# A change to a kernel

A Trainium2 kernel in raw Bass. Each change is traced through the code before it is run; then its result is given, and at the end why.

## The inputs

The reference program's inputs, by name, type and shape:

~~~text
x: float32 [8, 112, 512]
ctx_2048: float32 [8, 375, 512]
L0_attn_W_K: float32 [16, 128, 512]
L0_attn_W_Q: float32 [16, 128, 512]
L0_attn_W_V: float32 [16, 128, 512]
L0_attn_W_O: float32 [512, 2048]
L0_xattn_Wq: float32 [512, 512]
L0_xattn_Wk: float32 [512, 512]
L0_xattn_Wv: float32 [512, 512]
L0_ffn_gate_w: float32 [8, 512]
L0_ffn_expert_gate: float32 [8, 352, 512]
L0_ffn_expert_up: float32 [8, 352, 512]
L0_ffn_expert_down: float32 [8, 512, 352]
L0_ffn_shared_gate: float32 [704, 512]
L0_ffn_shared_up: float32 [704, 512]
L0_ffn_shared_down: float32 [512, 704]
~~~

## The kernel

This version passes the check below. Parts that the changes do not touch are left out, as marked.

~~~python
from contextlib import ExitStack
import concourse.bass as bass
from concourse import mybir
F32 = mybir.dt.float32
F32R = mybir.dt.float32r
U32 = mybir.dt.uint32
ALU = mybir.AluOpType
ACT = mybir.ActivationFunctionType
X = mybir.AxisListType.X
NB, T, D, NT = 8, 112, 512, 896
HT = NT // 2
KC = 4
NH, DH = 16, 128
M, MC, MS = 375, 3, 125
XH = 16
VW = 34
NE, NI, NCH = 8, 352, 28
class Queue:
    def __init__(self, name, sem):
        self.name, self.sem, self.n, self.ops, self.met = name, sem, 0, [], {}
    def needs(self, *tokens):
        for t in tokens:
# ... lines 23 to 28 left out
            if self.met.get(key, 0) < value:
                self.met[key] = value
                self.ops.append(("wait", sem, value))
    def __call__(self, fn, *tokens, inc=True):
        self.needs(*tokens)
        if inc:
            self.n += 1
            self.ops.append(("do", fn, self.sem))
# ... lines 37 to 39 left out
    def load(self, fn, lane, *tokens):
        self.needs(*tokens)
        lane[2] += 16
        self.ops.append(("dma", fn, lane[1]))
        return (lane[0], lane[1], lane[2])
    def last(self):
        return (self.name, self.sem, self.n) if self.n else None
# ... lines 47 to 54 left out
            else:
                a(eng).then_inc(b, 1)
def decoder_layer(nc, x_d, ctx_d, wqk_d, wv_d, wo_d, wqx_d, wkv_d, gw_d, moe_d, ident_d, mask_d, iota_d, out_d):
# ... lines 58 to 64 stand in the diff
                n *= s
            t = nc.alloc_sbuf_tensor_at(name, shape, dt, offset=place[0])
            place[0] += n + 31 & ~31
            assert place[0] <= top, (name, place[0], top)
            return t
# ... lines 70 to 72 left out
        pe, act, dve, pool, sp = (queue(n) for n in ("pe", "act", "dve", "pool", "sp"))
        def lane(name):
            return [name, stack.enter_context(nc.semaphore("d_" + name)), 0]
        def mm(out, w, m, start, stop, *needs, inc=False):
            return pe(lambda e: e.matmul(out, w, m, start=start, stop=stop), *needs, inc=inc)
        def mm3(out, w, m, first, last, *needs, inc=False):
            mm(out, w[0], m[0], first, False, *needs)
            mm(out, w[1], m[0], False, False)
            return mm(out, w[0], m[1], False, last, inc=inc)
        def tr(out, in_, idn, *needs, inc=False):
            return pe(lambda e: e.transpose(out, in_, idn), *needs, inc=inc)
        def copy_act(out, in_, *needs):
            return act(lambda e: e.activation(out, in_, ACT.Copy), *needs)
        def copy_dve(out, in_, *needs):
            return dve(lambda e: e.tensor_copy(out, in_), *needs)
        def tt(q, out, a, b, op, *needs):
            return q(lambda e: e.tensor_tensor(out, a, b, op), *needs)
        def split(out, src, *needs, lo=None):
            th = copy_act(out[0], src, *needs)
            return tt(lo or dve, out[1], src, out[0].bitcast(F32), ALU.subtract, th)
        def pair(name, shape):
            return sb(name + "_hi", shape, F32R), sb(name + "_lo", shape, F32R)
# ... lines 95 to 156 stand in the diff
        pj_free, s_free, tb_free = [None] * 4, [None] * 2, [None] * 2
        n_pj = [0]
        def pj_next():
# ... lines 160 to 169 left out
        def prep_wv(p, free):
            nonlocal wv_stage
            t = sp.load(lambda e: e.dma_start(wv_f[:, :, :], wv_d[p]), l_wv, wv_stage)
            wv_stage = split(at(wv, slice(None)), wv_f[:, :, :], t, free, lo=pool)
            return wv_stage
        def prep_wo(p, free):
            nonlocal wo_stage
            t = sp.load(lambda e: e.dma_start(wo_f[:, :, :], wo_d[p]), l_wo, wo_stage)
            wo_stage = split(at(wo, slice(None)), wo_f[:, :, :], t, free, lo=pool)
            return wo_stage
        t_wqk = [None] * NH
# ... lines 181 to 213 stand in the diff
                    for k in range(KC):
# ... lines 215 to 225 stand in the diff
        t_pt_pe = [None, None]
        def scores(h):
            q = qk[h % 2]
# ... lines 229 to 240 stand in the diff
                for c in range(4):
                    t_sm[g] = act(lambda e, g=g, c=c: e.activation(
                        pp[g][:, c, :], sm[g][:, c, :], ACT.Exp, bias=nm[g][:, c:c + 1], scale=ISQ,
# ... lines 244 to 249 left out
        t_pt = [None, None]
        def transpose_p(h):
            for g in range(2):
                for c in range(4):
# ... lines 254 to 286 stand in the diff
        normalise(0)
        for h in range(NH):
            if h + 1 < NH:
                project_qk(h + 1)
            if h + 2 < NH:
# ... lines 292 to 396 stand in the diff
            for k in range(KC):
                t = mm3(KB[i][0:MS, :], at(ctx[j], slice(None), k, slice(None)),
                        at(wkv, slice(None), k, hf, slice(None)), k == 0, k == KC - 1,
                        t_ctx[b, m], t_wkv, kb_free[i], inc=k == KC - 1)
            ctx_use[j] = t
            r = turn(n_row, 2)
            src = KB[i][0:MS, 0:256]
            t_sq, t_r = rms(r, src, MS, t)
# ... lines 405 to 424 stand in the diff
            row = kn[r][0:R, :].rearrange("p (h d) -> p h d", d=16)
            twice = row.unsqueeze(2).to_broadcast([R, XH, 2, 16])
            o = kk[r][0:R, :, :, :]
            if m == "q":
                hi, lo, first = o[:, :, 0:2, :], o[:, :, 2:4, :], o[:, :, 0, :]
            else:
                o = o.rearrange("p h (a c) d -> p h a c d", c=2)
                hi, lo, first = o[:, :, :, 0, :], o[:, :, :, 1, :], kk[r][0:R, :, 0, :]
            t = copy_dve(hi, twice, t, kk_free[r])
            first2 = first.bitcast(F32).unsqueeze(2).to_broadcast([R, XH, 2, 16])
            t = tt(dve, lo, twice, first2, ALU.subtract, t)
# ... lines 436 to 441 stand in the diff
                i = turn(n_tx, 2)
                for g in range(4):
                    tp = tr(TX[i][:, g * R:(g + 1) * R], s[:, 4 * c + g, :], ident[0:R, 0:R], t, tx_free[i], inc=g == 3)
                src = TX[i][:, 0:4 * R].rearrange("p (g t) -> p g t", g=4)
# ... lines 446 to 464 stand in the diff
                    t = mm(SX[i][0:MS, c * 2 * T:(c + 1) * 2 * T], kT[u % 2][:, 2 * q + c, m * MS:(m + 1) * MS],
                           qT[u % 2][:, 2 * q + c, :, :], True, True, t_kT[u], t_qT[u], sx_free[i], inc=c == 1)
                if m == MC - 1 and q == 3:
                    kT_free[u % 2] = qT_free[u % 2] = t
                e, p = turn(n_ee, 2), turn(n_ep, 6)
                t = act(lambda en, e=e, i=i: en.activation(ee[e][:, :], SX[i][0:MS, 0:4 * T], ACT.Exp, scale=0.25),
# ... lines 471 to 479 stand in the diff
                for m in range(MC):
                    p, t = probs[u, q, m]
                    w = vb[u % 2][:, m, 4 * q + c, :]
                    o = AB[0:VW, c * T:(c + 1) * T]
                    mm(o, w, ep[p][0][:, c * T:(c + 1) * T], m == 0, False, t, t_vb[u], t_one, ab_free)
                    t = mm(o, w, ep[p][1][:, c * T:(c + 1) * T], False, m == MC - 1, inc=c == 3)
                    if c == 3:
# ... lines 487 to 496 stand in the diff
            i, t = outs.pop((u, q))
            j = turn(n_tx, 2)
            for c in range(4):
                tp = tr(TX[j][0:T, c * VW:(c + 1) * VW], oo[i][:, c * T:(c + 1) * T], ident[0:VW, 0:VW], t,
# ... lines 501 to 503 left out
            t0 = dve(lambda e: e.reciprocal(zc[:, :], o[:, :, 32]), tp, t_zz)
            t1 = dve(lambda e: e.tensor_reduce(zz[:, :, :], o[:, :, 0:32].rearrange("p c (a d) -> p c d a", a=2),
                                               X, ALU.add), tp, t_zz)
# ... lines 507 to 523 stand in the diff
                        at(gw, slice(None), k, slice(None)), k == 0, k == KC - 1, t_xT3[b], t_gw, kb_free[i],
                        inc=k == KC - 1)
            l = KB[i][0:T, 0:NE]
# ... lines 527 to 537 left out
            t = dve(lambda e: e.tensor_scalar(w2[:, :], mx8[:, 0:2], r1[:, 3:4], None, ALU.mult), t)
            ta = dve(lambda e: e.tensor_scalar(cm0[:, :], iot[:, :], ixf[:, 0:1], w2[:, 0:1], ALU.is_equal, ALU.mult),
                     t, t0, t_iot)
# ... lines 541 to 621 stand in the diff
        t_cmc = copy_dve(cmc[:, :, :], comb[:, :, :], done_b)
        for e_ in range(NE):
            for n in range(2):
                i = turn(n_gu, 4)
                for c in range(4):
                    b = 4 * n + c
                    t = mm(GU[i][:, c * T:(c + 1) * T], cmc[:, b, e_:e_ + 1].to_broadcast([T, 128]), ident[0:T, 0:T],
                           True, True, t_cmc, gu_free[i], inc=c == 3)
                gu_free[i] = t_bc = copy_act(bc[:, e_, n * HT:(n + 1) * HT], GU[i][:, 0:HT], t)
# ... lines 631 to 651 stand in the diff
                for k in range(KC):
                    o = k * 256 + a * 128
                    t = mm3(GU[i[a]][:, 0:HT], at(w, slice(None), slice(o, o + 128)),
# ... lines 655 to 667 left out
                tm = tt(dve, hh[j][r:z, :], hh[j][r:z, :], bc[r:z, x_, n * HT:(n + 1) * HT], ALU.mult, t, t_bcs)
                r = z
            t = [t, dve.last()]
# ... lines 671 to 677 stand in the diff
                        at(w, slice(None), slice(1024, 1536)), c == 0, c == NCH - 1, t_hs[s], ac_free[b], inc=True)
                if c == NCH - 1:
                    y = b % 2
                    bb = 4 * n + b
                    ac_free[b] = tt(dve, yo[y][:, :], xs[:, bb, :], AC[b][0:T, :], ALU.add, t, yo_free[y])
# ... lines 683 to 696 stand in the diff
            block.gpsimd(pool.play)
            block.scalar(act.play)
            block.vector(dve.play)
            block.tensor(pe.play)
def kernel(x, ctx_2048, L0_attn_W_K, L0_attn_W_Q, L0_attn_W_V, L0_attn_W_O, L0_xattn_Wq, L0_xattn_Wk, L0_xattn_Wv,
# ... lines 702 to 706 left out
    def c(a):
        return np.ascontiguousarray(a)
# ... lines 709 to 713 left out
    wk, wq, wv = (np.asarray(a) for a in (L0_attn_W_K, L0_attn_W_Q, L0_attn_W_V))
    wqk = inner(np.concatenate([wq, wk], axis=1))
    wvp = inner(wv.reshape(NH // 2, 2 * DH, D))
    wo = np.asarray(L0_attn_W_O).T.reshape(NH // 2, 2, DH, D).transpose(0, 2, 1, 3)
    ctx = inner(np.asarray(ctx_2048).reshape(NB, MC, MS, D))
    wcat = np.concatenate([np.asarray(L0_xattn_Wk), np.asarray(L0_xattn_Wv)], axis=0)
    wcat = wcat.reshape(2, XH, 16, 2, D).transpose(0, 3, 1, 2, 4).reshape(2 * 512, D)
    wkv = inner(wcat).reshape(128, KC * 1024)
    wqx = inner(L0_xattn_Wq).reshape(128, KC * D)
    gw = inner(L0_ffn_gate_w)
# ... lines 724 to 730 left out
    dn[n:n + 2 * NI] = np.asarray(L0_ffn_shared_down).T
    upc = inner(up.reshape(2, NCH, 128, D).transpose(1, 0, 2, 3).reshape(NCH, 256, D)).reshape(NCH, 128, KC * 256)
# ... lines 733 to 739 stand in the diff
    }
    nc = bacc.Bacc("TRN2", target_bir_lowering=False, num_devices=1)
# ... lines 742 to 746 left out
~~~

## The check

Each version is built for the chip and then run in the instruction-level simulator with its race detector on. The run must end, and the outputs must be finite and agree with the reference within bounds. A version can fail by a data race, a semaphore race, a deadlock, NaN or inf, wrong values, a read of memory that it has not written, or a refusal by the build. The simulator fills memory that was never written with NaN and refuses most reads of bytes that still belong to an earlier tile.

## Change 1, to the kernel above

~~~diff
--- before.py
+++ after.py
@@ -58,7 +58,7 @@
     stack = ExitStack()
     with stack:
         place = [nc.sbuf_base + 63 & ~63]
-        top = nc.sbuf_usable_end
+        top = nc.sbuf_usable_end & ~31
         def sb(name, shape, dt):
             n = 4
             for s in shape[1:]:
@@ -95,62 +95,76 @@
         def at(p, *idx):
             return p[0].__getitem__(idx), p[1].__getitem__(idx)
         ident = sb("ident", [128, 128], F32)
-        mask = sb("mask", [T, T], F32)
         xs = sb("xs", [T, NB, D], F32)
         xT = pair("xT", [128, KC, NT])
-        st = sb("st", [T, NB, 6], F32)
-        mv = sb("mv", [T, NB, 2], F32)
-        ve = sb("ve", [T, NB], F32)
-        rstd = sb("rstd", [T, NB], F32)
-        half = sb("half", [128, 16], F32)
-        xn = [sb(f"xn{i}", [T, D], F32) for i in range(2)]
+        st = sb("st", [128, NB, 6], F32)
+        mv = sb("mv", [128, NB, 2], F32)
+        ve = sb("ve", [128, NB], F32)
+        rstd = sb("rstd", [128, NB], F32)
+        rt = [sb(f"rt{i}", [128, 16], F32) for i in range(2)]
+        epsc = sb("epsc", [128, 2], F32)
+        xn = [sb("xn0", [128, D], F32)]
         base = place[0]
-        t_half = pool(lambda e: e.memset(half[:, :], -0.5))
-        l_x = [lane("x0"), lane("x1")]
-        l_c = lane("const")
-        t_x = []
-        for i in range(2):
-            t_x.append(sp.load(lambda e, i=i: e.dma_start(
-                xs[:, 4 * i:4 * i + 4, :], x_d[4 * i:4 * i + 4].rearrange("b t d -> t b d")), l_x[i]))
-        t_id = sp.load(lambda e: e.dma_start(ident[:, :], ident_d), l_c)
-        t_id = sp.load(lambda e: e.dma_start(mask[:, :], mask_d), l_c)
+        act(lambda e: e.preload_act_table_set("natural_log_exp_and_others"), inc=False)
+        def rsqrt_start(y, v, t, *free):
+            t = act(lambda e: e.activation(y, v, ACT.Ln), t, *free)
+            return act(lambda e: e.activation(y, y, ACT.Exp, scale=-0.5), t)
+        def rsqrt_end(y, v, tmp, t, *free):
+            t = dve(lambda e: e.scalar_tensor_tensor(tmp, y, -0.5, y, ALU.mult, ALU.mult), t, *free)
+            t = tt(dve, tmp, tmp, v, ALU.mult, t)
+            return dve(lambda e: e.scalar_tensor_tensor(y, tmp, 1.5, y, ALU.add, ALU.mult), t)
+        rt_free = [None, None]
+        n_rt = [0]
+        xn_use = [2]
         xn_free = [None, None]
         n_xn = [0]
-        def ln_stats(bs, *needs):
-            a, z = bs[0], bs[-1] + 1
-            for b in bs:
-                t = dve(lambda e, b=b: e.bn_stats(st[:, b, :], xs[:, b, :]), *needs)
-                t = dve(lambda e, b=b: e.bn_aggr(mv[:, b, :], st[:, b, :]), t)
-            t = dve(lambda e: e.tensor_scalar(ve[:, a:z], mv[:, a:z, 1], 1e-5, None, ALU.add), t)
-            return tt(pool, rstd[:, a:z], ve[:, a:z], half[0:T, 0:z - a], ALU.pow, t, t_half)
-        def ln_apply(b, t_rstd, bank, free, x_free):
-            i = n_xn[0] % 2
+        def ln_stats(rows, j, R, *needs):
+            t = dve(lambda e: e.bn_stats(st[0:R, j, :], rows), *needs)
+            t = dve(lambda e: e.bn_aggr(mv[0:R, j, :], st[0:R, j, :]), t)
+            t = dve(lambda e: e.tensor_scalar(ve[0:R, j:j + 1], mv[0:R, j, 1:2], 1e-5, None, ALU.add), t)
+            return rsqrt_start(rstd[0:R, j:j + 1], ve[0:R, j:j + 1], t)
+        def ln_apply(rows, j, R, t_rstd, bank, free, x_free, at0):
+            i, r = n_xn[0] % xn_use[0], n_rt[0] % 2
             n_xn[0] += 1
-            t = dve(lambda e: e.tensor_scalar(xn[i][:, :], xs[:, b, :], mv[:, b, 0:1], rstd[:, b:b + 1],
-                                              ALU.subtract, ALU.mult), t_rstd, xn_free[i])
+            n_rt[0] += 1
+            t = rt_free[r] = rsqrt_end(rstd[0:R, j:j + 1], ve[0:R, j:j + 1], rt[r][0:R, 0:1], t_rstd, rt_free[r])
+            t = dve(lambda e: e.tensor_scalar(xn[i][0:R, :], rows, mv[0:R, j, 0:1], rstd[0:R, j:j + 1],
+                                              ALU.subtract, ALU.mult), t, xn_free[i])
             for k in range(KC):
-                tp = tr(bank[:, k * T:(k + 1) * T], xn[i][:, k * 128:(k + 1) * 128], ident[0:T, 0:T],
+                tp = tr(bank[:, k * R:(k + 1) * R], xn[i][0:R, k * 128:(k + 1) * 128], ident[0:R, 0:R],
                         t, t_id, free, inc=k == KC - 1)
             xn_free[i] = tp
-            return split(at(xT, slice(None), slice(None), slice(b * T, (b + 1) * T)),
-                         bank[:, 0:KC * T].rearrange("p (k t) -> p k t", k=KC), tp, x_free)
+            return split(at(xT, slice(None), slice(None), slice(at0, at0 + R)),
+                         bank[:, 0:KC * R].rearrange("p (k t) -> p k t", k=KC), tp, x_free)
+        NA = 7
+        xa = sb("xa", [128, NA, D], F32)
+        mask = sb("mask", [T, T], F32)
+        xn.append(sb("xn1", [128, D], F32))
         wqk_f = [sb(f"wqk_f{i}", [128, KC, 256], F32) for i in range(2)]
         wqk = [pair(f"wqk{i}", [128, KC, 256]) for i in range(2)]
         wv_f = sb("wv_f", [128, KC, 256], F32)
         wv = pair("wv", [128, KC, 256])
         wo_f = sb("wo_f", [128, 2, D], F32)
         wo = pair("wo", [128, 2, D])
-        qk = [pair(f"qk{i}", [128, 2, NT]) for i in range(2)]
-        vv = pair("vv", [T, NB, 256])
+        qk = [sb(f"qk{i}", [128, 2, NT], F32) for i in range(2)]
+        vv = [sb(f"vv{i}", [T, NB, 256], F32) for i in range(2)]
         sm = [sb(f"sm{i}", [T, 4, T], F32) for i in range(2)]
         pp = [sb(f"pp{i}", [T, 4, T], F32) for i in range(2)]
-        pt = [pair(f"pt{i}", [T, 4 * T]) for i in range(2)]
+        pt = [sb(f"pt{i}", [T, 4 * T], F32) for i in range(2)]
         zT = pair("zT", [128, 2, NT])
         nm = [sb(f"nm{i}", [T, 4], F32) for i in range(2)]
         rs = [sb(f"rs{i}", [T, 4], F32) for i in range(2)]
         rc = [sb(f"rc{i}", [T, 4], F32) for i in range(2)]
+        end_a = place[0]
+        ctx = [pair(f"ctx{i}", [128, KC, MS]) for i in range(2)]
+        start_p = place[0]
+        assert start_p <= top - 32768
+        place[0] = top - 32768
+        wkv = pair("wkv", [128, KC, 2, D])
+        l_x = [lane(f"x{i}") for i in range(NA)]
+        l_c, l_m = lane("ident"), lane("mask")
         l_wqk = [lane("wqk0"), lane("wqk1")]
-        l_wv, l_wo = lane("wv"), lane("wo")
+        l_wv, l_wo, l_wx = lane("wv"), lane("wo"), lane("wx")
         wqk_stage = [None, None]
         wv_stage = wo_stage = None
         PJ, SB_, TB = banks[0:4], banks[4:6], banks[6:8]
@@ -181,33 +195,46 @@
         t_pj = [None] * NH
         t_qk = [None] * NH
         t_sc = [None] * NH
+        t_x = []
+        for j in range(4):
+            t_x.append(sp.load(lambda e, j=j: e.dma_start(xa[:, j, :], x_d[j]), l_x[j]))
+            if j == 0:
+                t_id = sp.load(lambda e: e.dma_start(ident[:, :], ident_d), l_c)
+        t_xT = [None] * NA
+        t_rs = {}
+        def norm_first(j):
+            tb_free[j % 2] = t_xT[j] = ln_apply(xa[:, j, :], j, 128, t_rs[j], TB[j % 2], tb_free[j % 2], None, 128 * j)
         t_wqk[0] = prep_wqk(0, None)
+        for j in range(4, NA):
+            t_x.append(sp.load(lambda e, j=j: e.dma_start(xa[:, j, :], x_d[j]), l_x[j]))
         t_wvp = prep_wv(0, None)
+        for j in range(NA):
+            t_rs[j] = ln_stats(xa[:, j, :], j, 128, t_x[j])
+            if j >= 1:
+                norm_first(j - 1)
+        norm_first(NA - 1)
+        t_mask = sp.load(lambda e: e.dma_start(mask[:, :], mask_d), l_m)
         t_wqk[1] = prep_wqk(1, None)
         t_wop = prep_wo(0, None)
-        t_xT = [None] * NB
-        for g in range(2):
-            bs = list(range(4 * g, 4 * g + 4))
-            t = ln_stats(bs, t_x[g])
-            for b in bs:
-                tb_free[b % 2] = t_xT[b] = ln_apply(b, t, TB[b % 2], tb_free[b % 2], None)
         def project_qk(h):
             w = wqk[h % 2]
+            t_done = []
             for n in range(2):
                 for j in range(2):
                     i = pj_next()
                     for k in range(KC):
                         t = mm3(PJ[i][:, 0:HT], at(w, slice(None), k, slice(j * 128, j * 128 + 128)),
                                 at(xT, slice(None), k, slice(n * HT, n * HT + HT)), k == 0, k == KC - 1,
-                                t_wqk[h], t_xT[4 * n + 3], pj_free[i], inc=k == KC - 1)
-                    pj_free[i] = split(at(qk[h % 2], slice(None), j, slice(n * HT, n * HT + HT)),
-                                       PJ[i][:, 0:HT], t, t_sc[h - 2] if h >= 2 else None)
+                                t_wqk[h], t_xT[3 * n + 3], pj_free[i], inc=k == KC - 1)
+                    f = copy_act if j else copy_dve
+                    pj_free[i] = f(qk[h % 2][:, j, n * HT:n * HT + HT], PJ[i][:, 0:HT], t, t_sc[h - 2] if h >= 2 else None)
+                    t_done.append(pj_free[i])
             t_pj[h] = t
-            t_qk[h] = pj_free[i]
+            t_qk[h] = t_done
         t_av = [None] * NH
-        t_v = None
+        t_v = [None] * (NH // 2)
         def project_v(p):
-            nonlocal t_v
+            t_done = []
             for b in range(0, NB, 2):
                 i = pj_next()
                 for c in range(2):
@@ -215,11 +242,12 @@
                         t = mm3(PJ[i][0:T, c * 256:c * 256 + 256],
                                 at(xT, slice(None), k, slice((b + c) * T, (b + c + 1) * T)),
                                 at(wv, slice(None), k, slice(None)), k == 0, k == KC - 1,
-                                t_wvp, t_xT[b + c], pj_free[i], inc=k == KC - 1)
-                pj_free[i] = split(at(vv, slice(None), slice(b, b + 2), slice(None)),
-                                   PJ[i][0:T, :].rearrange("p (c n) -> p c n", c=2), t,
-                                   t_av[2 * p - 1] if p else None)
-            t_v = pj_free[i]
+                                t_wvp, t_xT, pj_free[i], inc=k == KC - 1)
+                f = copy_act if b % 4 else copy_dve
+                pj_free[i] = f(vv[p % 2][:, b:b + 2, :], PJ[i][0:T, :].rearrange("p (c n) -> p c n", c=2), t,
+                               t_av[2 * p - 3] if p >= 2 else None)
+                t_done.append(pj_free[i])
+            t_v[p] = t_done
             return t
         t_sm = [None, None]
         t_pn = [None, None]
@@ -229,12 +257,11 @@
             for g in range(2):
                 for c in range(4):
                     b = 4 * g + c
-                    t = mm3(SB_[g][0:T, c * T:(c + 1) * T], at(q, slice(None), 0, slice(b * T, (b + 1) * T)),
-                            at(q, slice(None), 1, slice(b * T, (b + 1) * T)), True, True,
-                            t_qk[h], s_free[g], inc=c == 3)
+                    t = mm(SB_[g][0:T, c * T:(c + 1) * T], q[:, 0, b * T:(b + 1) * T], q[:, 1, b * T:(b + 1) * T],
+                           True, True, t_qk[h], s_free[g], inc=c == 3)
                 t_sc[h] = t
                 t = tt(dve, sm[g][:, :, :], SB_[g][0:T, 0:4 * T].rearrange("p (c t) -> p c t", c=4),
-                       mask[:, :].unsqueeze(1).to_broadcast([T, 4, T]), ALU.add, t, t_id, t_sm[g])
+                       mask[:, :].unsqueeze(1).to_broadcast([T, 4, T]), ALU.add, t, t_mask, t_sm[g])
                 s_free[g] = t
                 t = dve(lambda e, g=g: e.tensor_reduce(nm[g][:, :], sm[g][:, :, :], X, ALU.max, negate=True), t)
                 t = dve(lambda e, g=g: e.tensor_scalar(nm[g][:, :], nm[g][:, :], ISQ, None, ALU.mult), t)
@@ -254,33 +281,40 @@
                     t = tr(TB[g][0:T, c * T:(c + 1) * T], pp[g][:, c, :], ident[0:T, 0:T], t_pn[g], tb_free[g],
                            inc=c == 3)
                 t_pt_pe[g] = t
-                tb_free[g] = t_pt[g] = split(at(pt[g], slice(None), slice(None)), TB[g][0:T, 0:4 * T], t,
-                                             t_av[h - 1] if h else None)
+                f = copy_act if g else copy_dve
+                tb_free[g] = t_pt[g] = f(pt[g][:, :], TB[g][0:T, 0:4 * T], t, t_av[h - 1] if h else None)
         t_wo_pe = None
         t_z = None
         def weighted_v(h):
             nonlocal t_z
             o = (h % 2) * 128
+            t_done = [t_z]
             for g in range(2):
                 i = pj_next()
                 for c in range(4):
-                    b = 4 * g + c
-                    t = mm3(PJ[i][:, c * T:(c + 1) * T], at(vv, slice(None), b, slice(o, o + 128)),
-                            at(pt[g], slice(None), slice(c * T, (c + 1) * T)), True, True,
-                            t_pt[g], t_v, pj_free[i], inc=c == 3)
+                    t = mm(PJ[i][:, c * T:(c + 1) * T], vv[h // 2 % 2][:, 4 * g + c, o:o + 128],
+                           pt[g][:, c * T:(c + 1) * T], True, True, t_pt[g], t_v[h // 2], pj_free[i], inc=c == 3)
                 pj_free[i] = split(at(zT, slice(None), h % 2, slice(g * HT, g * HT + HT)), PJ[i][:, 0:HT], t, t_wo_pe)
             t_av[h] = t
             t_z = pj_free[i]
-        t_res = [t_x[0]] * 4 + [t_x[1]] * 4
+        t_res = list(t_x)
         def project_o(p):
             nonlocal t_wo_pe
-            for b in range(NB):
+            for j in range(NA):
                 i = pj_next()
                 for c in range(2):
-                    t = mm3(PJ[i][0:T, :], at(zT, slice(None), c, slice(b * T, (b + 1) * T)),
+                    t = mm3(PJ[i][:, :], at(zT, slice(None), c, slice(j * 128, (j + 1) * 128)),
                             at(wo, slice(None), c, slice(None)), c == 0, c == 1, t_z, t_wop, pj_free[i], inc=c == 1)
-                pj_free[i] = t_res[b] = tt(dve, xs[:, b, :], xs[:, b, :], PJ[i][0:T, :], ALU.add, t, t_res[b])
+                pj_free[i] = t_res[j] = tt(dve, xa[:, j, :], xa[:, j, :], PJ[i][:, :], ALU.add, t, t_res[j])
             t_wo_pe = t
+        t_wkv = []
+        def prep_wkv(k, stage):
+            t = sp.load(lambda e: e.dma_start(wv_f[:, :, :].rearrange("p a n -> p (a n)"),
+                                              wkv_d[:, k * 1024:(k + 1) * 1024]), l_wx, stage)
+            t_wkv.append(split(at(wkv, slice(None), k), wv_f[:, :, :].rearrange("p (a b) n -> p a (b n)", a=2),
+                               t, lo=pool))
+        l_cx = [lane("cx0"), lane("cx1")]
+        t_ctx = {}
         project_qk(0)
         t_vpe = project_v(0)
         scores(0)
@@ -292,105 +326,132 @@
                 t_wqk[h + 2] = prep_wqk(h + 2, t_pj[h])
             if h % 2 == 0 and h + 2 < NH:
                 t_wvp = prep_wv(h // 2 + 1, t_vpe)
+            if h >= 13:
+                prep_wkv(h - 13, t_wkv[-1] if t_wkv else wv_stage)
             transpose_p(h)
             if h + 1 < NH:
                 scores(h + 1)
             weighted_v(h)
             if h + 1 < NH:
                 normalise(h + 1)
+            if h == NH - 1:
+                prep_wkv(3, t_wkv[-1])
+                for m in range(2):
+                    f = wo_f[:, :, :].rearrange("p a n -> p (a n)")[:, m * 512:m * 512 + 500]
+                    t = sp.load(lambda e, f=f, m=m: e.dma_start(f, ctx_d[0, m].rearrange("p a n -> p (a n)")),
+                                l_cx[m], wo_stage)
+                    t_ctx[0, m] = split(at(ctx[m], slice(None)), f.rearrange("p (a n) -> p a n", a=KC), t, lo=pool)
             if h % 2:
                 if h + 1 < NH:
                     t_vpe = project_v(h // 2 + 1)
                 project_o(h // 2)
                 if h + 1 < NH:
                     t_wop = prep_wo(h // 2 + 1, t_wo_pe)
+        l_r = [lane(f"r{b}") for b in range(NB)]
+        t_rows = []
+        for b in range(NB):
+            r = 0
+            while r < T:
+                j, p = (b * T + r) // 128, (b * T + r) % 128
+                n = min(T - r, 128 - p)
+                t = sp.load(lambda e, b=b, r=r, j=j, p=p, n=n: e.dma_start(xs[r:r + n, b, :], xa[p:p + n, j, :]),
+                            l_r[b], t_res[j])
+                r += n
+            t_rows.append(t)
         done_a = [q.last() for q in (pe, act, dve, pool)]
-        end_a = place[0]
-        place[0] = base
+        xn_use[0] = 1
         NU = 2 * NB
-        ctx_f = [sb(f"ctx_f{i}", [128, KC, MS], F32) for i in range(2)]
-        ctx = [pair(f"ctx{i}", [128, KC, MS]) for i in range(4)]
-        vb = [sb(f"vb{i}", [MS, MC, XH, VW], F32R) for i in range(2)]
-        sq = [sb(f"sq{i}", [MS, 256], F32) for i in range(2)]
-        kn = [sb(f"kn{i}", [MS, 256], F32) for i in range(2)]
-        ss = [sb(f"ss{i}", [MS, XH], F32) for i in range(2)]
-        rr = [sb(f"rr{i}", [MS, XH], F32) for i in range(2)]
-        kk = [sb(f"kk{i}", [MS, XH, 4, 16], F32R) for i in range(2)]
-        kT = [sb(f"kT{i}", [128, 8, M], F32R) for i in range(2)]
-        wx_f = nc.alloc_sbuf_tensor_at("wx_f", [128, 1024], F32, offset=place[0] - 12000)
-        qT = [sb(f"qT{i}", [128, 8, 2, T], F32R) for i in range(2)]
-        ee = [sb(f"ee{i}", [MS, 4 * T], F32) for i in range(2)]
-        ep = [pair(f"ep{i}", [MS, 4 * T]) for i in range(6)]
-        oo = [sb(f"oo{i}", [VW, 4 * T], F32) for i in range(1)]
-        zz = sb("zz", [T, 4, 16], F32)
-        zc = sb("zc", [T, 4], F32)
-        gw_f = sb("gw_f", [128, KC, NE], F32)
-        gw = pair("gw", [128, KC, NE])
-        pr = sb("pr", [T, NE], F32)
-        r1 = sb("r1", [T, 4], F32)
-        mx8 = sb("mx8", [T, 8], F32)
-        ix8 = sb("ix8", [T, 8], U32)
-        ixf = sb("ixf", [T, 8], F32)
-        w2 = sb("w2", [T, 2], F32)
-        cm0 = sb("cm0", [T, NE], F32)
-        cm1 = sb("cm1", [T, NE], F32)
-        comb = sb("comb", [T, NB, NE], F32)
-        iot = sb("iot", [T, NE], F32)
-        wqx = pair("wqx", [128, KC, D])
-        wkv = pair("wkv", [128, KC, 2, D])
-        end_b = place[0]
-        l_wx, l_cx = lane("wx"), [lane("cx0"), lane("cx1")]
-        t_wx = list(done_a)
+        place[0] = start_p
+        def sbl(name, shape, dt):
+            n = 4
+            for s in shape[1:]:
+                n *= s
+            n = n + 31 & ~31
+            for region in regions:
+                if region[0] + n <= region[1]:
+                    t = nc.alloc_sbuf_tensor_at(name, shape, dt, offset=region[0])
+                    region[0] += n
+                    return t
+            raise AssertionError((name, regions))
+        regions = [[base, base + NA * D * 4]]
+        ep = []
+        for i in range(4):
+            ep.append((sbl(f"ep{i}_hi", [MS, 4 * T], F32R), sbl(f"ep{i}_lo", [MS, 4 * T], F32R)))
+        regions = [[base + NA * D * 4, end_a], [start_p, top - 32768]]
+        def pairl(name, shape):
+            return sbl(name + "_hi", shape, F32R), sbl(name + "_lo", shape, F32R)
+        kT = [sbl(f"kT{i}", [128, 8, M], F32R) for i in range(2)]
+        qT = [sbl(f"qT{i}", [128, 8, 2, T], F32R) for i in range(2)]
+        wqx = pairl("wqx", [128, KC, D])
+        vb = [sbl(f"vb{i}", [MS, MC, XH, VW], F32R) for i in range(2)]
+        kk = [sbl(f"kk{i}", [MS, XH, 4, 16], F32R) for i in range(2)]
+        ctx += [pairl(f"ctx{i}", [128, KC, MS]) for i in (2, 3)]
+        ctx_f = [sbl(f"ctx_f{i}", [128, KC, MS], F32) for i in range(2)]
+        wx_f = sbl("wx_f", [128, 256], F32)
+        ee = [sbl(f"ee{i}", [MS, 4 * T], F32) for i in range(2)]
+        ep += [pairl(f"ep{i}", [MS, 4 * T]) for i in (4, 5)]
+        oo = [sbl(f"oo{i}", [VW, 4 * T], F32) for i in range(2)]
+        sq = [sbl(f"sq{i}", [MS, 256], F32) for i in range(2)]
+        kn = [sbl(f"kn{i}", [MS, 256], F32) for i in range(2)]
+        ss = [sbl(f"ss{i}", [MS, XH], F32) for i in range(2)]
+        rr = [sbl(f"rr{i}", [MS, XH], F32) for i in range(2)]
+        rq = [sbl(f"rq{i}", [MS, XH], F32) for i in range(2)]
+        zz = sbl("zz", [T, 4, 16], F32)
+        zc = sbl("zc", [T, 4], F32)
+        gw_f = sbl("gw_f", [128, KC, NE], F32)
+        gw = pairl("gw", [128, KC, NE])
+        pr = sbl("pr", [T, NE], F32)
+        r1 = sbl("r1", [T, 4], F32)
+        mx8 = sbl("mx8", [T, 8], F32)
+        ix8 = sbl("ix8", [T, 8], U32)
+        ixf = sbl("ixf", [T, 8], F32)
+        w2 = sbl("w2", [T, 2], F32)
+        cm0 = sbl("cm0", [T, NE], F32)
+        cm1 = sbl("cm1", [T, NE], F32)
+        comb = sbl("comb", [T, NB, NE], F32)
+        iot = sbl("iot", [T, NE], F32)
+        t_wqx = []
         t = None
-        t_wkv = []
-        for k in range(KC):
-            t = sp.load(lambda e, k=k: e.dma_start(wx_f[:, :], wkv_d[:, k * 1024:(k + 1) * 1024]), l_wx, done_a, t)
-            t = split(at(wkv, slice(None), k), wx_f[:, :].rearrange("p (a n) -> p a n", a=2), t, done_a, lo=pool)
-            t_wkv.append(t)
-        t_wkv = t
-        for k in range(2):
-            t = sp.load(lambda e, k=k: e.dma_start(wx_f[:, :], wqx_d[:, k * 1024:(k + 1) * 1024]), l_wx, t)
-            t = split(at(wqx, slice(None), slice(2 * k, 2 * k + 2)),
-                      wx_f[:, :].rearrange("p (a n) -> p a n", a=2), t, done_a, lo=pool)
+        for k in range(2 * KC):
+            t = sp.load(lambda e, k=k: e.dma_start(wx_f[:, :], wqx_d[:, k * 256:(k + 1) * 256]), l_wx, done_a, t)
+            t = split(at(wqx, slice(None), k // 2, slice(k % 2 * 256, k % 2 * 256 + 256)), wx_f[:, :], t, done_a, lo=pool)
         t_wqx = t
-        t = sp.load(lambda e: e.dma_start(gw_f[:, :, :], gw_d), l_wx, t)
-        t_iot = sp.load(lambda e: e.dma_start(iot[:, :], iota_d), l_wx)
-        t_gw = split(at(gw, slice(None)), gw_f[:, :, :], t_iot, done_a, lo=pool)
         t_one = None
         for i in range(2):
-            t_one = pool(lambda e, i=i: e.memset(vb[i][:, :, :, 32:33].bitcast(F32), 1.0), done_a)
+            pool(lambda e, i=i: e.memset(vb[i][:, :, :, 32:33].bitcast(F32), 1.0), done_a)
             t_one = pool(lambda e, i=i: e.memset(vb[i][:, :, :, 33:34].bitcast(F32), 0.0), done_a)
-            t_one = pool(lambda e, i=i: e.memset(qT[i][:, :, :, :].bitcast(F32), 0.0), done_a)
+        t_zero = [dve(lambda e, i=i: e.memset(qT[i][:, :, :, :].bitcast(F32), 0.0), done_a) for i in range(2)]
         KB, SX, AB, TX = banks[0:2], banks[2:5], banks[5], banks[6:8]
-        kb_free, sx_free, tx_free = [done_a] * 2, [done_a] * 3, [done_a] * 2
-        ab_free = done_a
+        kb_free, sx_free, tx_free = pj_free[0:2], [pj_free[2], pj_free[3], s_free[0]], list(tb_free)
+        ab_free = s_free[1]
         n_kb, n_sx, n_tx, n_ep = [0], [0], [0], [0]
         def turn(c, n):
             i = c[0] % n
             c[0] += 1
             return i
         ctx_stage = [done_a, done_a]
-        ctx_use = [done_a] * 4
-        t_ctx = {}
+        ctx_use = [None, None, done_a, done_a]
         def load_ctx(b, m):
             n = b * MC + m
+            if b >= NB:
+                return
             i, j = n % 2, n % 4
             t = sp.load(lambda e: e.dma_start(ctx_f[i][:, :, :], ctx_d[b, m]), l_cx[i], ctx_stage[i])
             ctx_stage[i] = t_ctx[b, m] = split(at(ctx[j], slice(None)), ctx_f[i][:, :, :], t, ctx_use[j], lo=pool)
-        vb_free, kT_free, qT_free = [done_a] * 2, [done_a, t_wqx], [done_a] * 2
+        vb_free, kT_free, qT_free = [done_a] * 2, [done_a] * 2, [done_a] * 2
         sq_free, kn_free, kk_free = [done_a] * 2, [done_a] * 2, [done_a] * 2
         t_kT, t_qT, t_vb = [None] * NU, [None] * NU, [None] * NU
         rows = {}
         n_row = [0]
         def rms(i, src, R, t):
-            t = act(lambda e: e.activation(sq[i][0:R, :], src, ACT.Square), t, sq_free[i])
-            t_sq = t
+            t_sq = t = act(lambda e: e.activation(sq[i][0:R, :], src, ACT.Square), t, sq_free[i])
             t = dve(lambda e: e.tensor_reduce(ss[i][0:R, :], sq[i][0:R, :].rearrange("p (h d) -> p h d", d=16),
                                               X, ALU.add), t, kn_free[i])
             sq_free[i] = t
-            t = dve(lambda e: e.tensor_scalar(ss[i][0:R, :], ss[i][0:R, :], 1.0 / 16, 1e-6, ALU.mult, ALU.add), t)
-            return t_sq, tt(pool, rr[i][0:R, :], ss[i][0:R, :], half[0:R, 0:XH], ALU.pow, t, t_half)
+            return t_sq, dve(lambda e: e.tensor_scalar(ss[i][0:R, :], ss[i][0:R, :], 1.0 / 16, 1e-6, ALU.mult, ALU.add), t)
         def kv_rows(u, m):
+            if u >= NU:
+                return
             b, hf = u // 2, u % 2
             j = (b * MC + m) % 4
             i = turn(n_kb, 2)
@@ -405,20 +466,32 @@
             v = KB[i][0:MS, 256:512].rearrange("p (h d) -> p h d", d=16)
             vh, vl = vb[u % 2][:, m, :, 0:16], vb[u % 2][:, m, :, 16:32]
             t = copy_act(vh, v, t, vb_free[u % 2], t_one)
+            t_r = rsqrt_start(rr[r][0:MS, :], ss[r][0:MS, :], t_r)
             t_vb[u] = tt(dve, vl, v, vh.bitcast(F32), ALU.subtract, t, vb_free[u % 2])
             rows[u, m] = (i, r, src, MS, [t_sq, t_r, t_vb[u]])
+            if hf and m < 2:
+                load_ctx(b + 1, m + 1)
+            if hf and m == 2:
+                load_ctx(b + 2, 0)
         def q_rows(u):
+            if u >= NU:
+                return
             b, hf = u // 2, u % 2
             i = turn(n_kb, 2)
             for k in range(KC):
                 t = mm3(KB[i][0:T, 0:256], at(xT, slice(None), k, slice(b * T, (b + 1) * T)),
                         at(wqx, slice(None), k, slice(hf * 256, hf * 256 + 256)), k == 0, k == KC - 1,
                         t_xT2[b], t_wqx, kb_free[i], inc=k == KC - 1)
+            t_q_pe[b] = t
             r = turn(n_row, 2)
             t_sq, t_r = rms(r, KB[i][0:T, 0:256], T, t)
+            t_r = rsqrt_start(rr[r][0:T, :], ss[r][0:T, :], t_r)
             rows[u, "q"] = (i, r, KB[i][0:T, 0:256], T, [t_sq, t_r])
         def finish_rows(u, m):
+            if u >= NU:
+                return
             i, r, src, R, t = rows.pop((u, m))
+            t = rsqrt_end(rr[r][0:R, :], ss[r][0:R, :], rq[r][0:R, :], t)
             t = tt(dve, kn[r][0:R, :].rearrange("p (h d) -> p h d", d=16), src.rearrange("p (h d) -> p h d", d=16),
                    rr[r][0:R, :].unsqueeze(2).to_broadcast([R, XH, 16]), ALU.mult, t, kn_free[r])
             kb_free[i] = t
@@ -436,6 +509,8 @@
             kn_free[r] = t
             rows[u, m] = (r, R, t)
         def turn_rows(u, m):
+            if u >= NU:
+                return
             r, R, t = rows.pop((u, m))
             s = kk[r][0:R, :, :, :].bitcast(F32).rearrange("p (g h) a d -> p g (h a d)", h=2)
             for c in range(2):
@@ -446,19 +521,21 @@
                 if m == "q":
                     for o in range(2):
                         tx_free[i] = copy_act(qT[u % 2][64 * o:64 * o + 64, 4 * c:4 * c + 4, o, :],
-                                              src[64 * o:64 * o + 64], tp, qT_free[u % 2], t_one)
+                                              src[64 * o:64 * o + 64], tp, qT_free[u % 2], t_zero)
                     t_qT[u] = tx_free[i]
                 else:
                     tx_free[i] = copy_act(kT[u % 2][:, 4 * c:4 * c + 4, m * MS:(m + 1) * MS], src, tp, kT_free[u % 2])
                     t_kT[u] = tx_free[i]
             kk_free[r] = tp
-        ee_free, ep_free = [done_a] * 2, [done_a] * 6
+        ee_free, ep_free = [done_a] * 2, [done_a + t_rows] * 6
         oo_free = [done_a] * 2
         probs = {}
         outs = {}
         n_ee = [0]
         n_oo = [0]
         def score_quad(u, q):
+            if u >= NU:
+                return
             for m in range(MC):
                 i = turn(n_sx, 3)
                 for c in range(2):
@@ -471,9 +548,11 @@
                         t, ee_free[e])
                 sx_free[i] = t
                 t = copy_dve(ep[p][0][:, :], ee[e][:, :], t, ep_free[p])
-                t = tt(dve, ep[p][1][:, :], ee[e][:, :], ep[p][0][:, :].bitcast(F32), ALU.subtract, t)
+                t = tt(pool if m in LO_POOL else dve, ep[p][1][:, :], ee[e][:, :], ep[p][0][:, :].bitcast(F32),
+                       ALU.subtract, t, ep_free[p])
                 ee_free[e] = t
                 probs[u, q, m] = (p, t)
+        LO_POOL = (1,)
         def value_quad(u, q):
             nonlocal ab_free
             for c in range(4):
@@ -487,10 +566,11 @@
                         ep_free[p] = t
             if q == 3:
                 vb_free[u % 2] = t
-            i = turn(n_oo, 1)
+            i = turn(n_oo, 2)
             ab_free = copy_act(oo[i][:, :], AB[0:VW, 0:4 * T], t, oo_free[i])
             outs[u, q] = (i, ab_free)
         t_zz = done_a
+        t_row2 = list(t_rows)
         def out_quad(u, q):
             nonlocal t_zz
             b, hf = u // 2, u % 2
@@ -507,17 +587,92 @@
             tx_free[j] = t1
             t = tt(dve, zz[:, :, :], zz[:, :, :], zc[:, :].unsqueeze(2).to_broadcast([T, 4, 16]), ALU.mult, t0, t1)
             n = (hf * XH + 4 * q) * 16
-            t_zz = t_res[b] = tt(dve, xs[:, b, n:n + 64].rearrange("p (c d) -> p c d", d=16),
-                                 xs[:, b, n:n + 64].rearrange("p (c d) -> p c d", d=16), zz[:, :, :], ALU.add,
-                                 t, t_res[b])
-        t_xT3, t_comb = [None] * NB, [None] * NB
+            t_zz = t_row2[b] = tt(dve, xs[:, b, n:n + 64].rearrange("p (c d) -> p c d", d=16),
+                                  xs[:, b, n:n + 64].rearrange("p (c d) -> p c d", d=16), zz[:, :, :], ALU.add,
+                                  t, t_row2[b], t_ln[b])
+        t_ln = [None] * NB
+        t_xT2, t_xT3, t_comb = [None] * NB, [None] * NB, [None] * NB
         t_q_pe = [None] * NB
         t_rt = done_a
+        t_n2, t_n3 = {}, {}
+        def second_norm(b, part):
+            if b >= NB:
+                return
+            if part == 0:
+                t_n2[b] = ln_stats(xs[:, b, :], b, T, t_rows[b], t_xa)
+            else:
+                j = turn(n_tx, 2)
+                tx_free[j] = t_xT2[b] = ln_apply(xs[:, b, :], b, T, t_n2[b], TX[j], tx_free[j], done_a, b * T)
+                t_ln[b] = t_xT2[b]
+        def third_norm(b, part):
+            if b < 0:
+                return
+            if part == 0:
+                t_n3[b] = ln_stats(xs[:, b, :], b, T, t_row2[b])
+            else:
+                j = turn(n_tx, 2)
+                tx_free[j] = t_xT3[b] = ln_apply(xs[:, b, :], b, T, t_n3[b], TX[j], tx_free[j], t_q_pe[b], b * T)
+        t_xa = t_xT[NA - 1]
+        load_ctx(0, 2)
+        load_ctx(1, 0)
+        kv_rows(0, 0)
+        second_norm(0, 0)
+        finish_rows(0, 0)
+        kv_rows(0, 1)
+        second_norm(0, 1)
+        turn_rows(0, 0)
+        finish_rows(0, 1)
+        kv_rows(0, 2)
+        turn_rows(0, 1)
+        finish_rows(0, 2)
+        q_rows(0)
+        turn_rows(0, 2)
+        finish_rows(0, "q")
+        kv_rows(1, 0)
+        turn_rows(0, "q")
+        finish_rows(1, 0)
+        score_quad(0, 0)
+        t = sp.load(lambda e: e.dma_start(gw_f[:, :, :], gw_d), l_wx, t_wqx)
+        t_iot = sp.load(lambda e: e.dma_start(iot[:, :], iota_d), l_wx)
+        t_gw = split(at(gw, slice(None)), gw_f[:, :, :], t_iot, done_a, lo=pool)
+        for u in range(NU):
+            n = u + 1
+            b, hf = u // 2, u % 2
+            score_quad(u, 1)
+            q_rows(n)
+            turn_rows(n, 0)
+            value_quad(u, 0)
+            finish_rows(n, "q")
+            score_quad(u, 2)
+            kv_rows(n, 1)
+            value_quad(u, 1)
+            out_quad(u, 0)
+            if hf == 0:
+                third_norm(b - 1, 0)
+            finish_rows(n, 1)
+            turn_rows(n, "q")
+            score_quad(u, 3)
+            kv_rows(n, 2)
+            value_quad(u, 2)
+            out_quad(u, 1)
+            if hf == 0:
+                second_norm(b + 1, 0)
+            finish_rows(n, 2)
+            turn_rows(n, 1)
+            value_quad(u, 3)
+            out_quad(u, 2)
+            if hf == 0:
+                third_norm(b - 1, 1)
+                second_norm(b + 1, 1)
+            turn_rows(n, 2)
+            kv_rows(n + 1, 0)
+            out_quad(u, 3)
+            score_quad(n, 0)
+            finish_rows(n + 1, 0)
+        third_norm(NB - 1, 0)
+        third_norm(NB - 1, 1)
         def route(b):
             nonlocal t_rt
-            t = ln_stats([b], t_res[b])
-            j = turn(n_tx, 2)
-            tx_free[j] = t_xT3[b] = ln_apply(b, t, TX[j], tx_free[j], t_q_pe[b])
             i = turn(n_kb, 2)
             for k in range(KC):
                 t = mm3(KB[i][0:T, 0:NE], at(xT, slice(None), k, slice(b * T, (b + 1) * T)),
@@ -541,81 +696,18 @@
             tb = dve(lambda e: e.tensor_scalar(cm1[:, :], iot[:, :], ixf[:, 1:2], w2[:, 1:2], ALU.is_equal, ALU.mult),
                      t, t0)
             t_rt = t_comb[b] = tt(dve, comb[:, b, :], cm0[:, :], cm1[:, :], ALU.add, ta, tb)
-        load_ctx(0, 0)
-        load_ctx(0, 1)
-        kv_rows(0, 0)
-        finish_rows(0, 0)
-        load_ctx(0, 2)
-        t = ln_stats(list(range(NB)), t_res)
-        t_xT2 = [None] * NB
         for b in range(NB):
-            j = turn(n_tx, 2)
-            tx_free[j] = t_xT2[b] = ln_apply(b, t, TX[j], tx_free[j], done_a)
-        turn_rows(0, 0)
-        kv_rows(0, 1)
-        finish_rows(0, 1)
-        turn_rows(0, 1)
-        kv_rows(0, 2)
-        finish_rows(0, 2)
-        turn_rows(0, 2)
-        q_rows(0)
-        finish_rows(0, "q")
-        turn_rows(0, "q")
-        score_quad(0, 0)
-        for u in range(NU):
-            n = u + 1 if u + 1 < NU else None
-            def ahead(f, *a):
-                if n is not None:
-                    f(n, *a)
-            if n is not None and n % 2 == 1 and n // 2 + 1 < NB:
-                load_ctx(n // 2 + 1, 0)
-            score_quad(u, 1)
-            ahead(kv_rows, 0)
-            if n is not None and n % 2 == 1 and n // 2 + 1 < NB:
-                load_ctx(n // 2 + 1, 1)
-            value_quad(u, 0)
-            ahead(finish_rows, 0)
-            ahead(q_rows)
-            if n is not None:
-                t_q_pe[n // 2] = pe.last()
-            score_quad(u, 2)
-            out_quad(u, 0)
-            ahead(turn_rows, 0)
-            ahead(finish_rows, "q")
-            ahead(kv_rows, 1)
-            if n is not None and n % 2 == 1 and n // 2 + 1 < NB:
-                load_ctx(n // 2 + 1, 2)
-            value_quad(u, 1)
-            ahead(turn_rows, "q")
-            ahead(finish_rows, 1)
-            score_quad(u, 3)
-            out_quad(u, 1)
-            ahead(kv_rows, 2)
-            ahead(turn_rows, 1)
-            value_quad(u, 2)
-            ahead(finish_rows, 2)
-            out_quad(u, 2)
-            value_quad(u, 3)
-            ahead(turn_rows, 2)
-            if n is not None:
-                score_quad(n, 0)
-            out_quad(u, 3)
-            if u % 2:
-                route(u // 2)
+            route(b)
         done_b = [q.last() for q in (pe, act, dve, pool)]
-        place[0] = end_b
-        bc = sb("bc", [128, NE, NT], F32) if False else None
-        comb_end = end_b
         place[0] = base
         bc = sb("bc", [128, NE, NT], F32)
         we_f = [sb(f"we_f{i}", [128, 1536], F32) for i in range(2)]
-        assert place[0] < (nc.sbuf_base + 63 & ~63) + 16384 * 16
         sg = [sb(f"sg{i}", [128, HT], F32) for i in range(2)]
         hh = [sb(f"hh{i}", [128, HT], F32) for i in range(2)]
         hs = [pair(f"hs{i}", [128, HT]) for i in range(2)]
         yo = [sb(f"yo{i}", [T, D], F32) for i in range(2)]
         cmc = sb("cmc", [T, NB, NE], F32)
-        we = [pair(f"we{i}", [128, 1536]) for i in range(2)]
+        we = [pair(f"we{i}", [128, 1536]) for i in range(4)]
         AC, GU = banks[0:4], banks[4:8]
         ac_free, gu_free = [done_b] * 4, [done_b] * 4
         n_gu = [0]
@@ -631,21 +723,21 @@
         l_we = [lane("we0"), lane("we1")]
         l_out = [lane("out0"), lane("out1")]
         we_stage = [done_b, done_b]
-        we_free = [done_b, done_b]
+        we_free = [done_b] * 4
         t_bcs = act.last()
         def load_chunk(s):
             c = s % NCH
-            i = s % 2
+            i, j = s % 2, s % 4
             t = sp.load(lambda e: e.dma_start(we_f[i][:, :], moe_d[c]), l_we[i], we_stage[i])
-            t = copy_act(we[i][0][:, :], we_f[i][:, :], t, we_free[i])
-            we_stage[i] = tt(pool, we[i][1][:, :], we_f[i][:, :], we[i][0][:, :].bitcast(F32), ALU.subtract, t)
+            t = copy_act(we[j][0][:, :], we_f[i][:, :], t, we_free[j])
+            we_stage[i] = tt(pool, we[j][1][:, :], we_f[i][:, :], we[j][0][:, :].bitcast(F32), ALU.subtract, t)
             return we_stage[i]
         sg_free, hh_free, hs_free = [done_b] * 2, [done_b] * 2, [done_b] * 2
         yo_free = [done_b] * 2
-        t_we = {0: load_chunk(0), 1: load_chunk(1)}
+        t_we = {i: load_chunk(i) for i in range(3)}
         t_hs = {}
         def up(s):
-            n, c, w = s // NCH, s % NCH, we[s % 2]
+            n, c, w = s // NCH, s % NCH, we[s % 4]
             i = [turn(n_gu, 4), turn(n_gu, 4)]
             tg = []
             for a in range(2):
@@ -671,7 +763,7 @@
             hh_free[j] = t_hs[s] = split(at(hs[j], slice(None), slice(None)), hh[j][:, :], t, hs_free[j])
         t_end = []
         def down(s):
-            n, c, w = s // NCH, s % NCH, we[s % 2]
+            n, c, w = s // NCH, s % NCH, we[s % 4]
             j = s % 2
             for b in range(4):
                 t = mm3(AC[b][0:T, :], at(hs[j], slice(None), slice(b * T, (b + 1) * T)),
@@ -683,14 +775,14 @@
                     yo_free[y] = sp.load(lambda e, y=y, bb=bb: e.dma_start(out_d[bb], yo[y][:, :]), l_out[y], ac_free[b])
                     t_end.append(yo_free[y])
             hs_free[j] = t
-            we_free[j] = t
+            we_free[s % 4] = t
         for s in range(2 * NCH + 1):
             if s < 2 * NCH:
                 up(s)
             if s >= 1:
                 down(s - 1)
-                if s + 1 < 2 * NCH:
-                    t_we[s + 1] = load_chunk(s + 1)
+                if s + 2 < 2 * NCH:
+                    t_we[s + 2] = load_chunk(s + 2)
         sp.needs(*t_end)
         with nc.Block() as block:
             block.sync(sp.play)
@@ -733,7 +825,7 @@
     moe = np.concatenate([upc, dn.reshape(NCH, 128, D)], axis=2)
     i = np.arange(T)
     arrays = {
-        "x": c(x), "ctx": c(ctx), "wqk": c(wqk), "wv": c(wvp), "wo": c(wo), "wqx": c(wqx), "wkv": c(wkv), "gw": c(gw),
+        "x": c(x).reshape(7, 128, D), "ctx": c(ctx), "wqk": c(wqk), "wv": c(wvp), "wo": c(wo), "wqx": c(wqx), "wkv": c(wkv), "gw": c(gw),
         "moe": c(moe), "ident": np.eye(128, dtype=np.float32),
         "mask": np.where(i[:, None] >= i[None, :], 0.0, -1e10).astype(np.float32),
         "iota": np.tile(np.arange(NE, dtype=np.float32), (T, 1)),
~~~

### Trace

1. Hunks in order.
- `top` is rounded down to 32.
- `ident` and `xs` stay; `mask` and `xn1` move past `base`; `half` goes; `rt`, `epsc` and the 7-tile `xa` arrive. Pool `pow` becomes ACT Ln/Exp plus a DVE Newton step.
- `qk`, `vv` and `pt` become single F32 tiles, with `vv` doubled. `wkv` goes to `top - 32768`, and `ctx0/1` go behind `end_a`.
- Norm one and `project_o` run on 128-row tiles. Scores and weighted V use one F32 matmul.
- `wkv` and two ctx tiles are prepared inside phase A, through `wv_f` and `wo_f`.
- SBUF-to-SBUF DMAs refill `xs` from `xa`. Phase B uses the allocator `sbl`, and its first PSUM waits change.
- The phase B loop is reordered, `oo` is doubled, one `ep` low part runs on Pool, and routing moves after the loop.
- `we` gets four slots. The host reshapes `x` to (7,128,D).

2. Norm one. Does `t_xT[3 * n + 3]` cover the columns read? For n=0, columns 0..447 lie in tiles 0..3, so t_xT[3] suffices. For n=1, columns 448..895 reach tile 6, which is t_xT[6]. Each token is the DVE low subtract, which waits for the ACT high copy, and earlier tiles precede it on the DVE queue. Four 128-column transposes fill 512 fp32, one bank, which the Trainium skill's PSUM page gives as the limit.

3. Arithmetic of the root: y = exp(-0.5 ln v), tmp = (y·-0.5)·y, tmp·v, then (tmp+1.5)·y. That is Newton for v^-0.5. Each step waits for the last one's token. `rt_free[r]` is read as an argument before it is reassigned. Is `rstd` overwritten too soon by ACT in norm two? Its Ln waits for the `ve` write on DVE, which follows bn_stats waiting on `t_xa = t_xT[6]`, so all phase A readers are behind it. Norm three waits through `t_row2[b]`, which comes after `t_ln[b]`.

4. Phase A buffers.
- `qk[h % 2]` is rewritten after `t_sc[h - 2]`, the last score matmul of that slot.
- `vv[p % 2]` waits for `t_av[2 * p - 3]`; pair p-2 ends at head 2p-3, which agrees.
- `t_qk[h]` and `t_v[p]` are lists holding both engines' copies. The passing code already passes lists such as `done_a` as one token.
- Both operands of the new matmuls are F32. `zT` is guarded by `t_wo_pe`, and `t_z` is the latest DVE split.

5. Early weights. The last `prep_wv` is at h=12 (p=7). From h=13, k=0,1,2 load `wv_f` behind `wv_stage` and then behind the prior split; k=3 follows at h=15. Shapes: 1024 columns are viewed as [128,2,512], matching `at(wkv, :, k)`, and two halves of 16384 bytes fill exactly 32768. `wo_f` takes 500 columns per m at offsets 0 and 512 behind `wo_stage`, whose last user was p=7 at h=13. All of these finish in ACT and Pool operations counted in `done_a`.

6. Refill of `xs`. For b=0 the rows are 0..111 of tile 0, one DMA. For b=1, 16 rows come from tile 0 and 96 from tile 1. For b=7, the rows are partitions 16..127 of tile 6. Each waits for `t_res[j]`. Two DMAs may share lane `l_r[b]`, but only the full total of 32 is waited on, which the DMA page requires. `ep0..3` reuse `xa`: 8·1792 = 14336 = 7·512·4, and `ep_free = done_a + t_rows` holds their writers back, the Pool one included.

7. Space, in bytes.
- Fixed part: 512+16384+28672+192+64+32+32+128+32+2048 = 48096.
- Phase A from base: 121984 to `end_a`; ctx0/1 add 8064, so `start_p` is base+130048.
- Phase B from 14336: kT 24000, qT 14336, wqx 16384, vb 13056, kk 8192, ctx2/3 8064, ctx_f 4032, wx_f 1024, ee 3584, ep4/5 7168, oo 3584, sq and kn 4096, ss 128. The end is 121984, exactly `end_a`.
- The rest (rr, rq, zz, zc, gates, comb, iot) is 1472 in the second region.
- Total: 48096+130048+1472+32768 = 212384. The old phase B sums to 211840, so the proven room is 544 short. The SBUF page's about 208 KiB (212992) leaves 608 before the unseen `sbuf_base`. The printed lines do not settle this; it likely fits.

8. First PSUM use in phase B. KB waits `pj_free[0:2]`; SX waits pj_free[2], pj_free[3] and s_free[0] for bank 4; AB waits s_free[1] for bank 5; TX waits `tb_free`. Each is the last reader of that bank. SBUF writes that start early still wait: `sq_free`, `vb_free`, `kk_free` and `kT_free` are `done_a`, and `qT` waits `t_zero` on DVE.

9. Loop order, by slots.
- KB alternates kv(0,0)=0, kv(0,1)=1, kv(0,2)=0, q=1, kv(1,0)=0, then q(n)=1, kv(n,1)=0, kv(n,2)=1, kv(n+1,0)=0. Each is finished before its slot returns.
- `kk`: finish(n,q) uses row 1 after turn(0,q); finish(n,1) uses row 0 after turn(n,0); finish(n,2) uses row 1 after turn(n,q); finish(n+1,0) follows turn(n,1).
- `ep`: at most two quads, six slots, are live; value(u,0) precedes score(u,2).
- `oo`: value(u,2) follows out(u,0), and value(u+1,0) follows out(u,2). The line setting `oo_free` is left out.
- `vb[u % 2]` is refilled by kv(n+1,0) after value(u,3).
- At u=15 every helper with n=16 or 17 returns at `u >= NU`.

10. Context: kv_rows(1,0) loads n=4 into j=0 after `ctx_use[0]` is set; m=1 loads n=5 into j=1; m=2 loads n=6 into j=2. kv_rows(3,0) loads n=7 into j=3. (1,0) is n=3, loaded in the prologue. No key is missing.

11. `xT` reuse: norm two of b+1 runs at u=2b, and q_rows(2b+2) runs at u=2b+1. Norm three of b-1 waits `t_q_pe[b - 1]`, last set by q_rows(2b-1). `out_quad` waits `t_ln[b]`, so it does not alter `xs` under norm two.

12. Could a bank collide, reads against reads included? In `kv_rows` ACT does Square and the V copy; the DVE subtract waits for that copy, and `finish_rows` follows on DVE. Other banks have one reader engine at a time.

13. Phase C: total 28672+12288+3584+3584+7168+4096+256+49152 = 108800 from base, below `comb`, which sits past base+130048, so the early `we_f` DMA cannot overwrite it. Slot (s+2)%4 was last used by s-2, whose `we_free` is set in iteration s-1. Slots for s=0,1,2 are primed, and s=1 loads 3.

14. Deadlock: every token is created before its waiter in one program order, and each queue plays in that order, so no cycle can form.

15. The riskiest new access is `ep` over `xa` while the refill DMAs read it; `ep_free = [done_a + t_rows] * 6` closes it. What remains is the close space sum, the unseen signature of `preload_act_table_set`, and left-out routing lines. No fault is established; the forecast is a pass, with a build refusal as the main alternative.

Verdict before the run: it passes the check (chance of passing: 80 in 100).

### Result

The version passed the check.

## Why change 1 passed

A near version failed with a data race:

~~~text
RaceCondition: Single-core race (core 0)
WRITE(oo_131) without proper synchronization with prior op READ(oo_131) which is PE instruction #2479, but this WRITE is only synchronized with PE instructions through #2478.
Prior Instruction I-10032 :  PE Matmult out=[dt.float32@bank7_set:[[512, 112], [1, 34]]] in=[dt.float32@ident_49_set:[[128, 34], [1, 34]], dt.float32@oo_131_set:[[448, 34], [1, 112]]] start_tensor_calc=True stop_tensor_calc=True is_transpose=True tile_size=(64, 128) tile_position=(0, 0) 
[cut]
~~~

From that version to this one:

~~~diff
--- before.py
+++ after.py
@@ -388,8 +388,8 @@
         ctx += [pairl(f"ctx{i}", [128, KC, MS]) for i in (2, 3)]
         ctx_f = [sbl(f"ctx_f{i}", [128, KC, MS], F32) for i in range(2)]
-        wx_f = sbl("wx_f", [128, 512], F32)
+        wx_f = sbl("wx_f", [128, 256], F32)
         ee = [sbl(f"ee{i}", [MS, 4 * T], F32) for i in range(2)]
         ep += [pairl(f"ep{i}", [MS, 4 * T]) for i in (4, 5)]
-        oo = [sbl("oo", [VW, 4 * T], F32)]
+        oo = [sbl(f"oo{i}", [VW, 4 * T], F32) for i in range(2)]
         sq = [sbl(f"sq{i}", [MS, 256], F32) for i in range(2)]
         kn = [sbl(f"kn{i}", [MS, 256], F32) for i in range(2)]
@@ -413,7 +413,7 @@
         t_wqx = []
         t = None
-        for k in range(KC):
-            t = sp.load(lambda e, k=k: e.dma_start(wx_f[:, :], wqx_d[:, k * D:(k + 1) * D]), l_wx, done_a, t)
-            t = split(at(wqx, slice(None), k), wx_f[:, :], t, done_a, lo=pool)
+        for k in range(2 * KC):
+            t = sp.load(lambda e, k=k: e.dma_start(wx_f[:, :], wqx_d[:, k * 256:(k + 1) * 256]), l_wx, done_a, t)
+            t = split(at(wqx, slice(None), k // 2, slice(k % 2 * 256, k % 2 * 256 + 256)), wx_f[:, :], t, done_a, lo=pool)
         t_wqx = t
         t_one = None
@@ -567,5 +567,5 @@
             if q == 3:
                 vb_free[u % 2] = t
-            i = turn(n_oo, 1)
+            i = turn(n_oo, 2)
             ab_free = copy_act(oo[i][:, :], AB[0:VW, 0:4 * T], t, oo_free[i])
             outs[u, q] = (i, ab_free)
~~~

The fragile place is `oo`, because the new loop emits `value_quad(u, 1)` immediately before `out_quad(u, 0)`. The ACT copy of quad 1 is therefore queued before quad 0's transposes have read their tile.

Two lines keep this right: `oo = [sbl(f"oo{i}", ...) for i in range(2)]` and `i = turn(n_oo, 2)`. Quads alternate slots. The next writer of slot 0, `value_quad(u, 2)`, waits for its own matmul token `t`. Its matmuls are queued behind `out_quad(u, 0)`'s transposes, and the PSUM page says matmuls complete in program order.

The near version had one `oo` and `turn(n_oo, 1)`. There the copy waits for its last value matmul and for `oo_free[0]`, which cannot yet hold quad 0's transposes, because they are emitted later. The following transpose waits for the earlier quad's write, already met, so it reads `oo_131` while the copy may overwrite it. The message fits: the write is synchronised through PE #2478, and the read is PE #2479, a transpose of `oo_131`. Likely those are the last value matmul and the first transpose; the message does not name the quad.

The kernel before the change also had one slot, but its order put `out_quad(u, 0)` before `value_quad(u, 1)`, and likewise for later quads. The deciding rule comes from the code: a slot's next write must follow, on a waited token, the last read.

On a chip. No chip run of this version is shown, and a pass in the simulator leaves that open.

The trace in hindsight. The forecast was right. Step 9 decided it: it put `value(u,2)` after `out(u,0)` and `value(u+1,0)` after `out(u,2)`, the two-slot distance that the near version lacks. It left the `oo_free` line open, yet the printed `t` wait already closes the reuse. Step 15 ranked `ep` over `xa` as riskiest; that access is held by `done_a + t_rows`. Step 9's `turn(0,q)` names the last reader of `kk` row 1 for the first pass only; from u=1 it is `turn(u,2)`, which also precedes `finish(n,q)`. The sums of steps 7 and 13 recount to the printed 212384, 211840, 544, 608 and 108800. The result settles the three doubts that step 15 left open: the unseen `sbuf_base` leaves enough space, the build accepts `preload_act_table_set`, and the left-out routing lines pass the check. Step 4's lists as tokens rested on left-out lines of `needs`.

To carry over. When a software pipeline is reordered so that a producer runs one stage ahead of its consumer, count for each staging tile how many values are live between write and last read. Check that the slot count, and the token the next writer waits on, cover that distance.
